# A change to a kernel

A Trainium2 kernel in raw Bass. Each change is traced through the code before it is run; then its result is given, and at the end why.

## The inputs

From the reference program:

~~~python
kernel_name = 'mk_gnn_preln_d2_gnn_r32_5d701c'
~~~

The reference program's inputs, by name, type and shape:

~~~text
x: float32 [3125, 160]
src: int32 [53125]
dst: int32 [53125]
edge_attr_16: float32 [53125, 16]
edge_attr_4: float32 [53125, 4]
node_vec1: float32 [3125, 1]
L0_gnn_gamma_s: float32 [64]
L0_gnn_beta_s: float32 [64]
L0_gnn_gamma_v: float32 [32]
L0_gnn_Ws_src: float32 [64, 64]
L0_gnn_Wv_src: float32 [32, 32]
L0_gnn_Ws_dst: float32 [64, 64]
L0_gnn_Wv_dst: float32 [32, 32]
L0_gnn_W_rbf: float32 [16, 224]
L0_gnn_W_alpha: float32 [96, 64]
L0_gnn_alpha_dot: float32 [1, 4, 16]
L0_gnn_Ws_val: float32 [96, 64]
L0_gnn_Wv_val: float32 [128, 32]
L0_gnn_Wg: float32 [64, 32]
L0_gnn_w2_ss: float32 [64]
L0_gnn_w2_sv: float32 [64]
L0_gnn_w2_vs: float32 [32]
L0_gnn_w2_vv0: float32 [32]
L0_gnn_w2_vv1: float32 [32]
L0_gnn_Ws_vlin: float32 [96, 64]
L0_gnn_Wv_vlin: float32 [128, 32]
L0_gnn_Wps: float32 [64, 64]
L0_gnn_Wpv: float32 [32, 32]
L1_gnn_wm000: float32 [64, 1, 64]
L1_gnn_wm011: float32 [64, 1, 32]
L1_gnn_wm101: float32 [32, 1, 32]
L1_gnn_wm110: float32 [32, 1, 64]
L1_gnn_lm0: float32 [64, 64]
L1_gnn_lm1: float32 [32, 32]
L1_gnn_wu000: float32 [64, 64, 64]
L1_gnn_wu011: float32 [64, 32, 32]
L1_gnn_wu101: float32 [32, 64, 32]
L1_gnn_wu110: float32 [32, 32, 64]
L1_gnn_lu0: float32 [64, 64]
L1_gnn_lu1: float32 [32, 32]
~~~

## The kernel

This version passes the check below. Parts that the changes do not touch are left out, as marked.

~~~python
from contextlib import ExitStack
import concourse.bass as bass
from concourse import mybir
F32 = mybir.dt.float32
BF16 = mybir.dt.bfloat16
F16 = mybir.dt.float16
I32 = mybir.dt.int32
ALU = mybir.AluOpType
ACT = mybir.ActivationFunctionType
AX = mybir.AxisListType
N, E = 3125, 53125
CS, CV = 64, 32
D = CS + 3 * CV
H = 4
# ... lines 15 to 18 left out
T = 4
# ... lines 20 to 29 left out
Q = 128
EP = 53248
GE = EP // (T * Q)
WE = T * Q
TB = 8 * T
# ... lines 35 to 37 left out
Y_AT, R_AT, DST_AT, POS_AT, RANK_AT = 2, 6, 23, 24, 25
HI, LO = 49, 64
# ... lines 40 to 59 left out
class Event:
    def __init__(self, sem, per):
        self.sem, self.per = sem, per
    def value(self, g, k=None):
        return g.number(self.per, self.per if k is None else k + 1)
class Ring:
    def __init__(self, sems, per):
        self.sems, self.per = sems, per
    def of(self, g):
        return self.sems[g.off % len(self.sems)]
# ... lines 70 to 72 left out
class Group:
    def __init__(self, i, off, stride=2, end=G):
        self.i, self.off, self.stride, self.end = i, off, stride, end
        self.b = off % 2
    def back(self, n):
        return Group(self.i, self.off - n, self.stride, self.end)
    def ahead(self, n):
        return self.back(-n)
    def number(self, per, plus=0):
        return self.i * (self.stride * per) + (self.off * per + plus)
    def exists(self):
        return not (isinstance(self.i, int) and not 0 <= self.off < self.end)
def wait(eng, event, g, k=None):
    if not g.exists():
        return
    if isinstance(event, Ring):
        eng.wait_ge(event.of(g), event.value(g))
    else:
        eng.wait_ge(event.sem, event.value(g, k))
class Count:
    def __init__(self, sem, step=1):
        self.sem, self.step, self.n = sem, step, 0
# ... lines 95 to 98 left out
    def wait(self, eng, n=None):
        eng.wait_ge(self.sem, self.n if n is None else n)
def build(nc, x, src, dst, edge4, edges, dst_at, w, out):
    ctx = ExitStack()
    with ctx:
# ... lines 104 to 106 left out
        def sem(name):
            stage_of["sems"].append(stage_of["ctx"].enter_context(nc.semaphore(name)))
            return stage_of["sems"][-1]
# ... lines 110 to 121 left out
        def event(name, per=1):
            return Event(sem(name), per)
        def pair(name, per):
            return Ring([sem(f"{name}_even"), sem(f"{name}_odd")], per)
        def ring(name, n, per):
            return Ring([sem(f"{name}_{k}") for k in range(n)], per)
# ... lines 128 to 137 left out
        ps = ctx.enter_context(nc.psum_tensor("ps", [128, 8, 512], F32))
        xs = sb("xs", [P, NT, D])
        hs = sb("hs", [P, NT, D])
        ident = sb("ident", [128, 128])
        before = sb("before", [128, 128])
        first_row = sb("first_row", [128, 128])
        places = sb("places", [128, 128])
        after = sb("after", [HI, HI])
# ... lines 146 to 153 left out
        def part(width, dt=F32):
            a = cut["at"]
            cut["at"] = a + width
            assert cut["at"] <= 41000, cut["at"]
            v = room[:, a:a + width]
            return v if dt == F32 else v.bitcast(dt)
# ... lines 160 to 165 left out
        n_out = part(2 * D)[0:P].rearrange("p (k c) -> p k c", k=2)
        gam, gam_v = part(2 * CS), part(1)
        wA, wB = part(256), part(64)
        zero_row = part(SW)[0:P]
        places_i = part(128, I32)
        node_end = cut["at"]
        cut["at"] = 0
        e_pay = [part(T * PAY).rearrange("p (t c) -> p t c", t=T) for _ in range(4)]
        g_src = [part(T * D) for _ in range(2)]
        g_dst = [part(T * D) for _ in range(2)]
        outer = [part(T * 64).rearrange("p (t c) -> p t c", t=T) for _ in range(2)]
        feat = part(T * 256).rearrange("p (t c) -> p t c", t=T)
        oT = part(WE // 2)
        fT = [part(WE) for _ in range(2)]
        prod = [part(WE) for _ in range(5)]
        xv = part(WE)
        rl = part(WE)
        sg = part(WE)
# ... lines 184 to 191 stand in the diff
        ex_all = part(H * TB)
        ex = ex_all.rearrange("p (h t) -> p h t", h=H)
        vx = [part(T * SW).rearrange("p (t c) -> p t c", t=T) for _ in range(2)]
        local = [part(T * Q).rearrange("p (t e) -> p t e", t=T) for _ in range(2)]
        rows = [part(SW) for _ in range(8)]
        b_logit, b_rank = part(128), part(128)
        b_gap = part(129)
        b_fore, b_back = part(128), part(128)
        b_row = part(512)[0:1]
        b_link = part(129)[0:1]
        b_one = part(128)[0:1]
        b_step = part(128)[0:1]
        b_end = part(H * (TB + 1))[0:1].rearrange("p (h t) -> p h t", h=H)
        b_start = part(H * (TB + 1))[0:1].rearrange("p (h t) -> p h t", h=H)
        b_into = part(2 * H * TB)[0:1].rearrange("p (k c) -> p k c", k=2)
        b_rest = part(H)[0:1]
        b_slots = part(NTILE, I32)[0:1]
        b_was = part(1)[0:1]
        b_carry = part(2)
        b_max = part(128)
        place = part(TB)
# ... lines 213 to 220 left out
        wLr = part(H)
# ... lines 222 to 283 left out
        def settle(eng, k):
            eng.sem_inc(settled[k], 1)
# ... lines 286 to 305 left out
        pays_loaded, pays_placed = ring("pays_loaded", 4, 16), kept_ring("pays_placed", 4, 16 * T)
# ... lines 307 to 332 left out
        with nc.Block() as block:
            @block.sync
            def _(sp):
                rows_v = edges.rearrange("(p c) w -> p (c w)", p=Q)
                def load(g):
                    wait(sp, pays_placed, g.back(4))
                    sp.dma_start(s_pay[g.off % 4].rearrange("p t c -> p (t c)"),
                                 rows_v[:, bass.ds(g.number(T * PAY), T * PAY)]).then_inc(pays_loaded.of(g), 16)
# ... lines 341 to 382 left out
                for h in range(H):
                    a = w["alpha_dot"][0, h, :].rearrange("(a o) -> a o", o=1)
                    for r in (0, CS):
                        ld(wLr[r + h * CS // H:r + (h + 1) * CS // H, h:h + 1], a)
# ... lines 387 to 406 left out
                def store_rows(n):
                    wait(sp, projection_kept, n)
                    settle(sp, 1)
                    for k, table in enumerate((src_rows, dst_rows)):
                        rows = table[0:N, :].rearrange("(p j) c -> p j c", p=P)[:, bass.ds(n.number(1), 1), :]
# ... lines 412 to 415 left out
                def clear_rows(g):
# ... lines 417 to 427 left out
                    for table, width in [(proj_rows, PW)] + [(t, D) for t in aggs]:
                        sp.dma_start(table.rearrange("(p j) c -> p j c", p=P)[:, bass.ds(n.number(1), 1), :],
# ... lines 430 to 443 left out
            def _(pool):
# ... lines 445 to 448 left out
                nc.gpsimd.memset(ident[:, :], 0.0).then_inc(pool_step, 1)
# ... lines 450 to 460 left out
                nc.gpsimd.affine_select(out=ident[:, :], in_=ident[:, :], compare_op=ALU.not_equal, fill=1.0,
# ... lines 462 to 482 left out
                def body(g):
                    q = g.off % 4
                    wait(pool, pos_made, g)
                    settle(pool, 0)
                    for t in range(T):
                        nc.gpsimd.indirect_dma_start(in_order, bass.IndirectOffsetOnAxis(ap=s_pos[q][:, t:t + 1], axis=0),
                                                     s_pay[q][:, t, :], None).then_inc(pays_placed.of(g), 16)
# ... lines 490 to 493 left out
            def _(dve):
# ... lines 495 to 498 left out
                dv(nc.vector.tensor_copy(ident16, ident[:, :]))
# ... lines 500 to 507 left out
                def hots(c):
                    wait(dve, many_added, c.back(2))
                    v = many[c.b]
                    for o, at, n in ((v[:, 0:16 * HI], hi, HI), (v[:, 16 * HI:], lo, LO)):
                        nc.vector.tensor_tensor(o.rearrange("p (t c) -> p t c", t=16),
                                                at[:, bass.ds(c.number(16), 16)].unsqueeze(2).broadcast_to([Q, 16, n]),
# ... lines 514 to 557 left out
                def norms(j):
# ... lines 559 to 566 left out
                    if g == 8:
                        spot = lambda ins: ins.then_inc(spots_made, 1)
                        last, last_i = n_spot[:, 0:LO], n_spot_i[:, 0:LO]
                        spot(nc.vector.scalar_tensor_tensor(last, n_base[:, 0:LO], -1.0, n_hist, ALU.add, ALU.add))
                        dve.wait_ge(spots_made, 1)
                        spot(nc.vector.tensor_copy(last_i, last))
# ... lines 573 to 616 left out
                def group_hots(n):
# ... lines 618 to 620 left out
                    for o, at, c in ((s_hi[b], hi, HI), (s_lo[b], lo, LO)):
                        nc.vector.tensor_tensor(o, at[:, bass.ds(n.number(T), T)].unsqueeze(2).broadcast_to([Q, T, c]),
# ... lines 623 to 644 left out
                def body(j):
                    if j.ahead(1).exists():
# ... lines 647 to 663 left out
                mul(wLr[0:64, :], 0.2)
                mul(wLr[64:128, :], 0.8)
# ... lines 666 to 676 left out
            def _(act):
# ... lines 678 to 705 left out
                def project(n, u):
                    if u == 0:
# ... lines 708 to 710 left out
                        nc.scalar.activation(n_tile, nn[:, bass.ds(n.number(1), 1), :].rearrange("p o c -> p (o c)"), ACT.Copy
# ... lines 712 to 717 left out
                    if u == 3:
                        wait(act, projected, n)
                        if n.back(1).exists():
                            act.wait_ge(rows_stored_n, n.number(32))
# ... lines 722 to 729 left out
                def body(j):
# ... lines 731 to 735 left out
                    if j.back(1).exists():
# ... lines 737 to 749 left out
            def _(pe):
# ... lines 751 to 766 left out
                def project(n, u):
                    if u == 0:
                        wait(pe, nn_taken, n)
                        wait(pe, projection_kept, n.back(1))
                        settle(pe, 2)
                        nc.tensor.transpose(ps[:, 7, 0:P], n_tile[:, 0:128], ident[0:P, 0:P]).then_inc(nodes_turned.sem, 1)
                        nc.tensor.transpose(ps[0:32, 7, 128:128 + P], n_tile[:, 128:D], ident[0:P, 0:P]).then_inc(nodes_turned.sem, 1)
# ... lines 774 to 781 left out
                tr = nc.tensor.transpose
                mm = nc.tensor.matmul
                counts = ps[0:HI, 4, 0:T * LO]
                pe.wait_ge(starts_made, 1)
                mm(counts, ident[0:HI, 0:HI], n_start.rearrange("p t c -> p (t c)"), start=True, stop=True).then_inc(counts_set, 1)
                pe.wait_ge(counts_set, 9)
                def body(j):
# ... lines 789 to 791 left out
                    for t in range(T):
                        ins = tr(ps[:, b, t * Q:(t + 1) * Q], s_pay[q][:, t, DST_AT:DST_AT + 1].broadcast_to([Q, Q]), ident[:, :])
# ... lines 794 to 796 left out
                    settle(pe, 2)
                    for t in range(T):
                        ins = tr(ps[0:HI, 2 + b, t * Q // 2:(t + 1) * Q // 2].bitcast(BF16), s_hi[b][:, t, :], ident16)
# ... lines 800 to 802 left out
                    for t in range(T):
                        ins = mm(counts[:, LO * t:LO * (t + 1)], s_hi[b][:, t, :], s_lo[b][:, t, :], start=False, stop=True,
# ... lines 805 to 808 left out
                    for t in range(T):
                        mm(ps[:, 5 + b, 2 * LO * t:2 * LO * (t + 1)], s_hiT[b][:, t * Q:(t + 1) * Q], s_snap[b][:, t, :],
                           start=True, stop=True).then_inc(looked_up.sem, 1)
                sort_steps(pe, body)
        end_stage()
        begin_stage()
        places_cleared = sem("places_cleared")
        edges_loaded = ring("edges_loaded", 4, 16)
        nodes_gathered = kept_ring("nodes_gathered", 2, 2 * T * 16)
        outer_built = event("outer_built")
        feat_added, feat_dup = event("feat_added"), event("feat_dup")
        outer_turned, outer_kept = event("outer_turned"), event("outer_kept")
        f_turned, f_kept = event("f_turned", 2), event("f_kept", 2)
        l_made, prod_made = event("l_made", 5), event("prod_made", 5)
        x_made, v_made, xv_kept = event("x_made"), event("v_made"), event("xv_kept", 3)
        g_made, tg_made, sg_made = event("g_made"), event("tg_made"), event("sg_made", 2)
        gv_made = event("gv_made")
        lg_made, lg_kept = event("lg_made"), event("lg_kept", 2)
        us_made, u_made, zeroed = event("us_made"), event("u_made", T), event("zeroed")
        t0_made, comb, folded = event("t0_made", 4 * T), event("comb", 4 * T), event("folded")
# ... lines 829 to 835 stand in the diff
        rest_exp = event("rest_exp")
        carried, carry_kept = event("carried"), event("carry_kept")
        rest_step, fin_step, place_made = event("rest_step", 2), event("fin_step", 5), event("place_made")
        ex_ready, ex_turned, ex_kept = event("ex_ready"), event("ex_turned"), event("ex_kept")
        late_step = event("late_step", 2)
        ends_loaded, links_made, ends_at = sem("ends_loaded"), sem("links_made"), sem("ends_at")
        def steps(eng, body):
            for j in range(3):
                body(Group(0, j))
            with eng.Fori(0, (G - 5) // 2) as i:
                for u in range(2):
                    body(Group(i, u + 3))
            for j in range(G - 2, G + 1):
                body(Group(0, j))
        def halves(j):
            return j.exists(), j.back(1).exists()
        def edge_steps(eng, body):
            for j in range(16):
                body(Group(0, j, 8, GE))
# ... lines 855 to 859 left out
        def batch_of(j):
            s = Group(j.i, j.off // 8 - 1, 1, NBATCH)
            return s if j.off % 8 == 0 and s.exists() else None
        def batch_in(k):
            return Group(k.i, k.off // 8, 1, NBATCH)
        with nc.Block() as block:
            @block.sync
            def _(sp):
                def load(g):
                    q = g.off % 4
                    for event in (nodes_gathered, comb, t0_made, outer_built, lg_kept):
                        wait(sp, event, g.back(4))
                        settle(sp, 1)
                    sp.dma_start(e_pay[q], in_order[bass.ds(g.number(WE), WE), :].rearrange("(t p) c -> p t c", p=Q)
                                 ).then_inc(edges_loaded.of(g), 16)
                def store(k):
                    s = batch_in(k)
                    wait(sp, late_step, s)
                    settle(sp, 1)
                    u = k.off % 8
                    at = [sp.value_load(b_slots[0:1, bass.ds(k.number(T, t), 1)], min_val=0, max_val=N + NTILE) for t in range(T)]
                    for t in range(T):
                        wait(sp, rows_kept, k, t)
                        settle(sp, 1)
                        if t or k.back(1).exists():
                            sp.wait_ge(rows_stored, k.number(16 * T, 16 * t))
                            settle(sp, 1)
# ... lines 887 to 890 left out
                ld = lambda a, b: weights3_loaded(sp.dma_start(a, b, allow_slow_non_contiguous=True))
                ends = in_order.rearrange("(t e) w -> t e w", e=Q)
                for e, col, row in ((0, first_col, first_4), (Q - 1, last_col, last_4)):
                    of = ends[:, e, RANK_AT]
                    sp.dma_start(col, of.rearrange("(c p) -> p c", p=TP), allow_slow_non_contiguous=True).then_inc(ends_loaded, 16)
                    sp.dma_start(row, of.partition_broadcast(H), allow_slow_non_contiguous=True).then_inc(ends_loaded, 16)
                ld(rank_at, ranks[0:N].rearrange("(p j) -> p j", p=P))
                ld(spot_at, spots[0:N].rearrange("(p j) -> p j", p=P))
                ld(wPs[SC:SC + CS, 0:CS], w["Wps"])
                for k, (t, r, c) in enumerate(((wPs, V0, CS), (wPs, V1, CS + CV), (wPv, 0, 0))):
                    ld(t[r:r + CV, c:c + CV], w["Wpv"])
                m = {n: w[n].rearrange("u o w -> (u o) w") for n in ("wm000", "wm011", "wm101", "wm110")}
                ld(wMA[SC:SC + CS, 0:CV], m["wm011"])
                ld(wMA[SC:SC + CS, CV:CV + CS], w["lm0"])
                ld(wMA[SC:SC + CS, CV + 128:CV + 128 + CS], m["wm000"])
                for k, r in enumerate((V0, V1)):
                    ld(wMA[r:r + CV, CV + CS + k * CV:CV + CS + (k + 1) * CV], w["lm1"])
                    ld(wMA[r:r + CV, CV + 128 + CS + k * CV:CV + 128 + CS + (k + 1) * CV], m["wm101"])
# ... lines 909 to 920 stand in the diff
            def _(pool):
                nc.gpsimd.memset(room[:, keep_at:keep_at + 640 + 2 * CV], 0.0).then_inc(cleared3, 1)
                nc.gpsimd.memset(sg, 0.0).then_inc(places_cleared, 1)
                nc.gpsimd.memset(b_gap, 0.0).then_inc(places_cleared, 1)
                nc.gpsimd.memset(b_link, 0.0).then_inc(places_cleared, 1)
                nc.gpsimd.memset(b_end, LOW).then_inc(places_cleared, 1)
                nc.gpsimd.memset(b_start, LOW).then_inc(places_cleared, 1)
                nc.gpsimd.memset(b_was, LOW).then_inc(places_cleared, 1)
                nc.gpsimd.memset(rank0s[:, 0:1], 0.0).then_inc(places_cleared, 1)
                pool.wait_ge(places_cleared, 7)
                def gather(g):
                    b, q = g.b, g.off % 4
                    wait(pool, edges_loaded, g)
                    wait(pool, feat_added, g.back(2))
                    settle(pool, 0)
                    for t in range(T):
                        for to, table, c in ((g_src, src_rows, 0), (g_dst, dst_rows, 1)):
                            nc.gpsimd.indirect_dma_start(to[b][:, t * D:(t + 1) * D], None, table,
                                                         bass.IndirectOffsetOnAxis(ap=e_pay[q][:, t, c:c + 1].bitcast(I32), axis=0)
                                                         ).then_inc(nodes_gathered.of(g), 16)
                gather(Group(0, 0, 8, GE))
                gather(Group(0, 1, 8, GE))
                def body(j):
                    n = j.ahead(2)
                    if n.exists():
# ... lines 946 to 948 left out
            def _(dve):
# ... lines 950 to 984 left out
                    nc.vector.tensor_tensor(by_tile(prod[k]),
                                            ps[:, at:at + 2, 256 * half:256 * half + 256].rearrange("p b (i e) -> p b i e", i=2),
                                            by_tile(fT[f]), ALU.mult).then_inc(prod_made.sem, 1)
                def hot_places(k):
                    wait(dve, place_made, batch_in(k))
                    wait(dve, sm_made, k.back(2))
                    u = k.off % 8
                    nc.vector.tensor_tensor(local[k.b], places[:, :].unsqueeze(1).broadcast_to([Q, T, Q]),
                                            place[:, T * u:T * u + T].unsqueeze(2).broadcast_to([Q, T, Q]),
                                            ALU.is_equal).then_inc(local_made.sem, 1)
                def weigh(k):
                    b, u = k.b, k.off % 8
                    wait(dve, ex_kept, batch_in(k))
                    wait(dve, sm_made, k.back(2))
                    e = ex[:, :, T * u:T * u + T].rearrange("p h t -> p t h")
                    for a, n in HEADS:
                        nc.vector.tensor_tensor(
                            vx[b][:, :, a:a + H * n].rearrange("p t (h a) -> p t h a", h=H),
# ... lines 1003 to 1010 stand in the diff
                    nc.vector.tensor_tensor_scan(b_fore, b_gap[:, 0:Q], b_logit, LOW, ALU.add, ALU.max).then_inc(scanned.sem, 1)
                    nc.vector.tensor_tensor_scan(b_back[:, ::-1], b_gap[:, Q:0:-1], b_logit[:, ::-1], LOW, ALU.add, ALU.max
                                                 ).then_inc(scanned.sem, 1)
                def scan_batch(s):
                    fore, back, lead, tail = (b_row[:, 128 * k:128 * k + 128] for k in range(4))
                    heads = lambda v: v.rearrange("p (h t) -> p h t", h=H)
                    step = lambda ins: ins.then_inc(row_step.sem, 1)
                    wait(dve, ends_kept, s)
                    wait(dve, carried, s.back(1))
                    wait(dve, row_step, s.back(1))
                    step(nc.vector.tensor_tensor(b_link[:, 1:128], tail[:, 0:127], lead[:, 1:128], ALU.subtract))
                    wait(dve, row_step, s, 0)
                    step(nc.vector.tensor_tensor(heads(b_link[:, 0:128])[:, :, 0], b_was.broadcast_to([1, H]),
                                                 heads(lead)[:, :, 0], ALU.subtract))
                    step(nc.vector.tensor_tensor(b_one, lead, tail, ALU.subtract))
                    wait(dve, row_step, s, 2)
                    step(nc.vector.tensor_tensor(b_step, b_link[:, 0:128], b_one, ALU.add))
                    step(nc.vector.tensor_copy(b_was, tail[:, TB - 1:TB]))
                    wait(dve, row_step, s, 3)
                    for h in range(H):
                        step(nc.vector.tensor_tensor_scan(b_end[:, h, 1:TB + 1], heads(b_step)[:, h], heads(fore)[:, h],
# ... lines 1032 to 1034 left out
                    for h in range(H):
                        step(nc.vector.tensor_tensor_scan(b_start[:, h, TB - 1::-1], heads(b_one)[:, h, ::-1],
                                                          heads(back)[:, h, ::-1], LOW, ALU.add, ALU.max))
                    wait(dve, row_step, s, 13)
                    step(nc.vector.tensor_tensor(heads(b_into[:, 0]), b_end[:, :, 0:TB], heads(b_link[:, 0:128]), ALU.add))
                    step(nc.vector.tensor_tensor(heads(b_into[:, 1]), b_start[:, :, 1:TB + 1], heads(b_link[:, 1:129]), ALU.add))
# ... lines 1041 to 1047 left out
                def maxima(s):
                    wait(dve, carry_kept, s)
                    wait(dve, ends_turned, s)
                    nc.vector.tensor_tensor_scan(b_fore, b_gap[:, 0:Q], b_logit, b_carry[:, 0:1], ALU.add, ALU.max).then_inc(fin_step.sem, 1)
                    nc.vector.tensor_tensor_scan(b_back[:, ::-1], b_gap[:, Q:0:-1], b_logit[:, ::-1], b_carry[:, 1:2],
                                                 ALU.add, ALU.max).then_inc(fin_step.sem, 1)
                    wait(dve, fin_step, s, 1)
                    wait(dve, ex_turned, s.back(1))
                    nc.vector.tensor_tensor(b_max, b_fore, b_back, ALU.max).then_inc(fin_step.sem, 1)
                    wait(dve, fin_step, s, 2)
                    nc.vector.tensor_tensor(b_max, b_logit, b_max, ALU.subtract).then_inc(fin_step.sem, 1)
                    nc.vector.tensor_copy(b_end[:, :, 0], b_end[:, :, TB]).then_inc(fin_step.sem, 1)
                def places_in(s, k):
                    wait(dve, spread_kept, s)
                    wait(dve, local_made, k)
                    nc.vector.tensor_tensor(place, rank, rank0s[:, bass.ds(s.number(TB, 1), TB)], ALU.subtract).then_inc(place_made.sem, 1)
                def next_rows(s):
                    step = lambda ins: ins.then_inc(late_step.sem, 1)
                    first = rank0s[:, bass.ds(s.number(TB, 1), TB)]
                    at = bass.ds(s.number(TB), TB)
                    step(nc.vector.tensor_tensor(b_slots[:, at], first[0:1], tile_row[:, at], ALU.add))
                    step(nc.vector.tensor_copy(rank0s_i[0:1, bass.ds(s.number(TB), TB)], first[0:1]))
                def body(j):
                    new, old = halves(j)
                    g, n, k, s = j.back(1), j.ahead(1), j.back(LAG), batch_of(j)
                    if batch_of(g):
                        next_rows(batch_of(g))
                    later = k.ahead(1)
# ... lines 1076 to 1082 stand in the diff
                        nc.vector.memset(ht[g.off % 8][:, :, V0:V0 + 2 * CV], 0.0).then_inc(zeroed.sem, 1)
                    if new:
                        wait(dve, x_made, j.back(1))
                        wait(dve, v_made, j.back(1))
                        product(j, 0)
                        product(j, 1)
                    if old:
                        for t, c in SUMS[0:8]:
                            combine(g, t, c)
                    if new:
                        product(j, 2)
                        product(j, 3)
                        product(j, 4)
                    if old:
                        for t, c in SUMS[8:16]:
                            combine(g, t, c)
                        wait(dve, comb, g)
                        v = ht[g.off % 8][:, :, V0:V0 + 2 * CV]
                        nc.vector.tensor_tensor(v, v, ht[g.off % 8][:, :, D:HW], ALU.add).then_inc(folded.sem, 1)
# ... lines 1102 to 1104 left out
                    if n.exists():
                        features(n)
                        radial(n)
                    if later.exists():
# ... lines 1109 to 1133 left out
            def _(act):
                def keep(out_, in_, ev, scale=1.0):
                    nc.scalar.activation(out_, in_, ACT.Copy, scale=scale).then_inc(ev.sem, 1)
                def double(j):
                    wait(act, feat_added, j)
                    wait(act, f_turned, j.back(1))
                    keep(feat[:, :, D:D + 96].rearrange("p t (k c) -> p t k c", k=3),
                         feat[:, :, V2:V2 + 32].unsqueeze(2).broadcast_to([Q, T, 3, CV]), feat_dup)
                def keep_row(k, t):
                    if not k.exists():
                        return
                    u = k.off % 8
                    wait(act, sm_made, k, t)
                    if k.back(2).exists():
                        act.wait_ge(rows_stored, k.back(2).number(16 * T, 16 * (t + 1)))
                    keep(rows[(T * u + t) % 8], ps[:, 7, 0:SW], rows_kept)
                act.wait_ge(places_cleared, 7)
                def body(j):
                    new, old = halves(j)
                    g, k, s = j.back(1), j.back(LAG), batch_of(j)
                    if new:
                        wait(act, outer_turned, j)
                        wait(act, l_made, j.back(1))
                        keep(oT, ps[:, O_BANK, 0:WE // 2], outer_kept)
                    if s:
# ... lines 1159 to 1165 stand in the diff
                        wait(act, f_turned, j, 0)
                        wait(act, prod_made, j.back(1))
                        keep(fT[0], ps[:, F_BANK[0], :], f_kept)
                    keep_row(k, 0)
                    if old:
                        wait(act, vx_made, g.back(8))
                        wait(act, us_made, g)
                        h = ht[g.off % 8]
                    for t in range(T):
                        if t == 2 and new:
                            wait(act, f_turned, j, 1)
                            keep(fT[1], ps[:, F_BANK[1], :], f_kept)
                        if old:
                            for c, to, at, n in ((0, SC, 0, CS), (1, D, CS, CV), (2, D + CV, CS, CV), (3, V2, CS, CV)):
                                nc.scalar.activation(h[:, t, to:to + n], ps[:, 2, t * 96 + at:t * 96 + at + n], ACT.Copy,
                                                     scale=e_pay[g.off % 4][:, t, Y_AT + c:Y_AT + c + 1]).then_inc(t0_made.sem, 1)
                    keep_row(k, 1)
                    if s:
                        wait(act, ends_turned, s)
                        wait(act, row_step, s.back(1))
                        keep(b_row, ps[0:1, 7, :], ends_kept)
                    if new:
# ... lines 1188 to 1191 left out
                        keep(xv[64:128, :], ps[64:128, 2, :], xv_kept)
                    keep_row(k, 2)
                    if new:
                        keep(rl[0:64, :], ps[0:64, 2, :], xv_kept)
                        nc.scalar.activation(rl[64:128, :], ps[0:64, 2, :], ACT.Relu).then_inc(xv_kept.sem, 1)
                        wait(act, xv_kept, j, 0)
                        wait(act, us_made, j.back(1))
                        nc.scalar.activation(sg[64:128, :], xv[64:128, :], ACT.Tanh, scale=0.5).then_inc(sg_made.sem, 1)
                    if s:
                        wait(act, rest_step, s)
                        wait(act, carried, s.back(1))
                        settle(act, 3)
                        nc.scalar.activation(handed[:, bass.ds(s.number(1), 1), :].rearrange("p s h -> p (s h)"), b_rest, ACT.Exp
                                             ).then_inc(rest_exp.sem, 1)
                        wait(act, carried, s)
                        keep(b_carry, ps[:, 7, 0:2], carry_kept)
                    if new:
                        wait(act, g_made, j)
                        wait(act, gv_made, j.back(1))
                        nc.scalar.activation(tg[:, :], ps[0:96, 6, :], ACT.Tanh, scale=0.5).then_inc(tg_made.sem, 1)
                        wait(act, lg_made, j)
# ... lines 1213 to 1219 stand in the diff
                        nc.scalar.activation(sg[64:128, :], sg[64:128, :], ACT.Copy, bias=1.0).then_inc(sg_made.sem, 1)
                    keep_row(k, 3)
                    if s:
                        wait(act, fin_step, s, 3)
                        nc.scalar.activation(b_max, b_max, ACT.Exp).then_inc(ex_ready.sem, 1)
                        wait(act, ex_turned, s)
                        wait(act, vx_made, k)
                        keep(ex_all, ps[:, 7, 0:128], ex_kept)
                    if j.ahead(1).exists():
                        double(j.ahead(1))
                double(Group(0, 0, 8, GE))
                edge_steps(act, body)
            @block.tensor
            def _(pe):
                tr = nc.tensor.transpose
                mm = nc.tensor.matmul
                def weights_of(j, k):
                    if k == 0:
# ... lines 1238 to 1244 left out
                    for b in range(2):
                        ins = mm(ps[:, at + b, 256 * half:256 * half + 256], wL[k][64 * b:64 * b + 64, :], oT[64 * b:64 * b + 64, :],
                                 start=True, stop=True)
                    ins.then_inc(l_made.sem, 1)
                def scalars_terms(g):
                    wait(pe, sg_made, g)
                    wait(pe, lg_kept, g, 0)
                    for t in range(T):
                        ins = mm(ps[:, 2, t * 96:(t + 1) * 96], sg[:, t * Q:(t + 1) * Q], wUs, start=True, stop=True)
                    ins.then_inc(us_made.sem, 1)
                def vectors_terms(g, t):
# ... lines 1256 to 1260 left out
                    mm(ps[:, U_BANK[t], 0:UW], gv[:, t * Q:(t + 1) * Q], wUg[0:96, :], start=True, stop=True).then_inc(u_made.sem, 1)
                def sum_rows(k, t, s):
                    if not k.exists():
# ... lines 1264 to 1267 left out
                        wait(pe, rows_kept, k.back(1))
                    else:
                        wait(pe, rows_kept, k, t - 1)
                    if s and t < 3:
                        wait(pe, (spread_kept, spread_kept, ends_kept)[t], s)
                    elif s:
                        wait(pe, carry_kept, s)
                    mm(ps[:, 7, 0:SW], local[k.b][:, t, :], vx[k.b][:, t, :], start=True, stop=True).then_inc(sm_made.sem, 1)
                def body(j):
                    new, old = halves(j)
                    g, k, s = j.back(1), j.back(LAG), batch_of(j)
                    if new:
                        wait(pe, outer_built, j)
                        wait(pe, prod_made, j.back(1))
                        settle(pe, 2)
                        for t in range(0, T, 2):
                            ins = tr(ps[:, O_BANK, t * 64:t * 64 + 128], outer[j.b][:, t:t + 2, :].rearrange("p t c -> p (t c)"),
                                     ident[:, :])
                        ins.then_inc(outer_turned.sem, 1)
# ... lines 1287 to 1293 stand in the diff
                        wait(pe, feat_added, j)
                        for t in range(T):
                            ins = tr(ps[:, F_BANK[0], t * Q:(t + 1) * Q], feat[:, t, 0:128], ident[:, :])
                        ins.then_inc(f_turned.sem, 1)
                    sum_rows(k, 0, s)
                    if old:
                        scalars_terms(g)
                    if new:
                        wait(pe, outer_kept, j)
                        weights_of(j, 0)
                        weights_of(j, 1)
                        wait(pe, feat_dup, j)
                        for t in range(T):
                            ins = tr(ps[:, F_BANK[1], t * Q:(t + 1) * Q], feat[:, t, 128:256], ident[:, :])
                        ins.then_inc(f_turned.sem, 1)
                    if old:
                        vectors_terms(g, 0)
                        vectors_terms(g, 1)
                    if new:
# ... lines 1313 to 1316 left out
                    if s:
                        wait(pe, rows_kept, k, 1)
                        wait(pe, scanned, s)
                        for p, col in enumerate((b_fore[:, Q - 1:Q], b_back[:, 0:1], b_rank[:, 0:1], b_rank[:, Q - 1:Q])):
                            ins = tr(ps[0:1, 7, 128 * p:128 * p + 128], col, ident[:, :])
# ... lines 1322 to 1325 left out
                    sum_rows(k, 2, s)
                    if new:
                        wait(pe, t0_made, g)
                        wait(pe, prod_made, j)
                        mm(ps[:, 2, :], wX0, prod[0], start=True, stop=False)
                        mm(ps[:, 2, :], wX4, prod[4], start=False, stop=True).then_inc(x_made.sem, 1)
                        mm(ps[0:96, 5, :], wV4, prod[4], start=True, stop=True)
                        for p in range(3):
                            ins = mm(ps[32 * p:32 * p + 32, 5, :], wV[p], prod[1 + p], start=False, stop=True,
                                     skip_group_check=True)
                        ins.then_inc(v_made.sem, 1)
                    if s:
                        wait(pe, rows_kept, k, 2)
                        wait(pe, row_step, s)
                        for p in range(2):
                            ins = mm(ps[:, 7, p:p + 1], b_into[:, p], first_row[0:1, 0:1], start=True, stop=True)
                        ins.then_inc(carried.sem, 1)
                    if new:
                        wait(pe, xv_kept, j, 0)
# ... lines 1345 to 1352 stand in the diff
                        wait(pe, ex_ready, s)
                        wait(pe, rows_kept, k)
                        tr(ps[:, 7, 0:128], b_max, ident[:, :]).then_inc(ex_turned.sem, 1)
                pe.wait_ge(places_cleared, 7)
                edge_steps(pe, body)
        end_stage()
        cut["at"] = 0
        total = part(NT * SW)[0:P].rearrange("p (j c) -> p j c", j=NT)
        scratch_at = cut["at"]
        scratch = part(NT * D)[0:P].rearrange("p (j c) -> p j c", j=NT)
        top = part(NT * H)[0:P].rearrange("p (j h) -> p j h", j=NT)
        agg_rows = part(NT * D)[0:P].rearrange("p (j c) -> p j c", j=NT)
        h1_at = cut["at"]
        h1_rows = part(NT * D)[0:P].rearrange("p (j c) -> p j c", j=NT)
        stage3 = part(NT * PW)[0:P].rearrange("p (j c) -> p j c", j=NT)
        stat3 = part(8 * NT)[0:P].rearrange("p (k j) -> p k j", k=8)
        aA, aB = [part(128) for _ in range(2)], [part(128) for _ in range(2)]
        assert cut["at"] <= keep_at
        middle_at = cut["at"]
# ... lines 1372 to 1404 left out
        with nc.Block() as block:
# ... lines 1406 to 1442 left out
            def _(dve):
# ... lines 1444 to 1491 left out
                nc.vector.tensor_copy(link_4.rearrange("p (s t) -> p s t", t=TB)[:, 1:, 0], ps[0:H, 0, 1:NBATCH]).then_inc(factors_made, 1)
# ... lines 1493 to 1560 left out
            def _(pe):
                def turn_rows(n):
# ... lines 1563 to 1570 left out
                    nc.tensor.transpose(ps[:, g.b, 0:P], rows[:, 0:128], ident[0:P, 0:P]).then_inc(rows_turned.sem, 1)
                    nc.tensor.transpose(ps[0:32, g.b, 128:128 + P], rows[:, 128:D], ident[0:P, 0:P]).then_inc(rows_turned.sem, 1)
# ... lines 1573 to 1597 left out
                for k, (a, e) in enumerate(((0, 128), (128, SW))):
                    for c in range(4):
                        nc.tensor.transpose(ps[0:e - a, 5 + k, TP * c:TP * c + TP], last_rows[:, c, a:e], ident[0:TP, 0:TP]
                                            ).then_inc(lasts_turned, 1)
                pe.wait_ge(given_made, 4)
                for c in range(4):
                    for k, (a, e) in enumerate(((0, 128), (128, SW))):
                        bank, at = (7, c * SW) if c < 3 else (0, 0)
                        nc.tensor.transpose(ps[0:TP, bank, at + a:at + e], given_on[k][:, TP * c:TP * c + TP],
                                            ident[0:e - a, 0:e - a]).then_inc(given_turned, 1)
# ... lines 1608 to 1642 left out
        m_loaded, wins_loaded = ring("m_loaded", 4, 16), ring("wins_loaded", 4, 16 * T)
# ... lines 1644 to 1661 left out
        with nc.Block() as block:
            @block.sync
            def _(sp):
                def load(g):
                    q = g.off % 4
                    for event in (m_combined, m_firsts_made, vec_made, m_read):
                        wait(sp, event, g.back(4))
                        settle(sp, 1)
                    sp.dma_start(m_pay[q], in_order[bass.ds(g.number(WE), WE), :].rearrange("(t p) c -> p t c", p=Q)
                                 ).then_inc(m_loaded.of(g), 16)
                    at = [sp.value_load(rank0s_i[0:1, bass.ds(g.number(T, t), 1)], min_val=0, max_val=N) for t in range(T)]
                    for t in range(T):
                        sp.dma_start(m_win[q][:, t, :], proj_rows[bass.ds(at[t], Q), :]).then_inc(wins_loaded.of(g), 16)
# ... lines 1675 to 1687 left out
                def body(j):
                    n = j.ahead(2)
                    if n.exists():
# ... lines 1691 to 1693 left out
            def _(pool):
                nc.gpsimd.memset(room[:, w5_at:w5_end], 0.0).then_inc(cleared5, 1)
                def body(j):
                    k = j.back(2)
                    if not k.exists():
# ... lines 1699 to 1701 left out
                    for t in range(T):
                        wait(pool, m_kept, k, t // 2)
                        wait(pool, m_scattered[t], k.back(1))
                        settle(pool, 0)
# ... lines 1706 to 1712 left out
            def _(dve):
                nc.vector.tensor_copy(ident_b, ident[:, :]).then_inc(idents_made, 1)
                nc.vector.tensor_copy(ident_h, ident[:, :]).then_inc(idents_made, 1)
                def prepare(j):
# ... lines 1717 to 1720 left out
                    nc.vector.tensor_tensor(m_rel[b], m_pay[q][:, :, RANK_AT], rank0s[:, bass.ds(j.number(T, 1), T)],
# ... lines 1722 to 1770 left out
                def body(j):
# ... lines 1772 to 1777 left out
                    if j.ahead(1).exists():
# ... lines 1779 to 1788 left out
            def _(pe):
                def spread(j, col, identity, ev):
# ... lines 1791 to 1819 left out
                def body(j):
# ... lines 1821 to 1824 left out
                    if new:
                        wait(pe, m_prepared, j)
                        wait(pe, m_masked, j.back(1))
                        spread(j, m_rel[j.b], ident_b, rank_spread)
                    if k.exists():
# ... lines 1830 to 1832 left out
                    if new:
                        wait(pe, lt_made, j)
                        spread(j, m_src[j.b], ident_h, src_spread)
                    if k.exists():
# ... lines 1837 to 1840 left out
            def _(act):
# ... lines 1842 to 1855 left out
                def keep(k, p):
                    wait(act, m_summed, k, p)
                    for t in (2 * p, 2 * p + 1):
                        wait(act, m_scattered[t], k.back(2))
                    nc.scalar.activation(m_msg[k.b][:, 2 * p:2 * p + 2, :], ps[:, 1, 0:2 * D].rearrange("p (t c) -> p t c", t=2),
                                         ACT.Copy).then_inc(m_kept.sem, 1)
                def body(j):
# ... lines 1863 to 1872 left out
                    if k.exists():
                        keep(k, 0)
# ... lines 1875 to 1877 left out
                    if k.exists():
                        keep(k, 1)
# ... lines 1880 to 1924 left out
        with nc.Block() as block:
# ... lines 1926 to 2055 left out
            def _(act):
# ... lines 2057 to 2061 left out
                for r in (0, 64):
                    nc.scalar.activation(both[r:r + CS, :], ident[r:r + CS, r:r + CS], ACT.Copy).then_inc(both_made, 1)
# ... lines 2064 to 2066 left out
                def keep(out_, in_, ev):
                    nc.scalar.activation(out_, in_, ACT.Copy).then_inc(ev.sem, 1)
                def lift(j):
                    wait(act, q_started, tile(j - 1))
                    keep(ps[0:P, 6, 0:CS], x0a0[:, j, 0:CS], lifted)
                    keep(ps[0:P, 6, CS:CS + CV], x1[:, j, 0:CV], lifted)
                def keep_cat(j):
# ... lines 2074 to 2076 left out
                    keep(catx[j % 2], ps[:, 4 + n.b, 0:2 * P], kept)
                def keep_quad(j, k):
# ... lines 2079 to 2081 left out
                    keep(qT[(QUADS * j + k) % 3], ps[:, 4 + n.b, 0:W], kept)
# ... lines 2083 to 2088 left out
                for j in range(NT):
                    c = j // NJ + 1
                    if j % NJ == NJ - 1 and c < NBLOCK:
                        act.wait_ge(sums_added[c - 1], 16 * (T - 1))
                        agg, n = tab_sum[c % 2], slice(NJ * c, NJ * c + NJ)
                        keep(x0a0[:, n, CS:2 * CS], agg[:, :, 0:CS], cats_made)
                        for k in range(3):
                            keep(a1x1[:, n, k, 0:CV], agg[:, :, CS + k * CV:CS + (k + 1) * CV], cats_made)
# ... lines 2097 to 2103 left out
                    keep(sumT, ps[:, 7, 0:P], sum_kept)
                    wait(act, tile_made, tile(j))
                    keep(outs[:, j, :], ps[0:P, 7, 256:256 + D], tile_kept)
            @block.tensor
            def _(pe):
# ... lines 2109 to 2111 left out
                def turn_cat(j):
# ... lines 2113 to 2116 left out
                    nc.tensor.transpose(ps[:, 4 + n.b, 0:P], x0a0[:, j, :], ident[0:P, 0:P])
                    nc.tensor.transpose(ps[:, 4 + n.b, P:2 * P], x1_all[:, at:at + 128], ident[0:P, 0:P]).then_inc(turned.sem, 1)
                def turn_quad(j, k):
# ... lines 2120 to 2125 left out
                    for c in range(4):
                        at = 128 * (4 * k + c)
                        ins = nc.tensor.transpose(ps[:, 4 + n.b, c * P:(c + 1) * P], q[:, at:at + 128], ident[0:P, 0:P])
# ... lines 2129 to 2204 left out
~~~

## The check

Each version is built for the chip and then run in the instruction-level simulator with its race detector on. The run must end, and the outputs must be finite and agree with the reference within bounds. A version can fail by a data race, a semaphore race, a deadlock, NaN or inf, wrong values, a read of memory that it has not written, or a refusal by the build. The simulator fills memory that was never written with NaN and refuses most reads of bytes that still belong to an earlier tile.

## Change 1, to the kernel above

~~~diff
--- before.py
+++ after.py
@@ -184,8 +184,7 @@
         tg = part(WE)[0:96]
         gv = part(WE)[0:96]
         ht = [part(T * HW).rearrange("p (t c) -> p t c", t=T) for _ in range(8)]
-        logit_all = part(H * TB)
-        logit = logit_all.rearrange("p (h t) -> p h t", h=H)
+        logit_rows = [part(Q) for _ in range(2)]
         rank_all = part(H * TB)
         ranks_of = rank_all.rearrange("p (h t) -> p h t", h=H)
         rank = rank_all[:, 0:TB]
@@ -829,7 +828,8 @@
         vx_made, local_made = event("vx_made", 5), event("local_made")
         sm_made, rows_kept = event("sm_made", T), event("rows_kept", T)
         rows_stored = sem("rows_stored")
-        spread, spread_kept = event("spread"), event("spread_kept", 3)
+        spread, spread_kept = event("spread"), event("spread_kept", 2)
+        logits_moved = ring("logits_moved", 2, 16 * T)
         scanned = event("scanned", 3)
         ends_turned, ends_kept = event("ends_turned"), event("ends_kept")
         row_step = event("row_step", 16)
@@ -909,12 +909,23 @@
                     ld(wMA[r:r + CV, CV + 256 + k * CS:CV + 256 + (k + 1) * CS], m["wm110"])
                 for at, v in ((0, w["lm1"]), (CV, m["wm101"]), (2 * CV, m["wm110"])):
                     ld(wMB[0:CV, at:at + v.shape[-1]], v)
+                def move_logits(j):
+                    u = j.off % 8
+                    if u == 0:
+                        wait(sp, fin_step, batch_in(j).back(1), 3)
+                        settle(sp, 1)
+                    wait(sp, lg_kept, j, 0)
+                    settle(sp, 1)
+                    for t in range(T):
+                        sp.dma_start(b_logit[T * u + t:128:TB, :], logit_rows[j.b][32 * t:32 * t + H, :]).then_inc(logits_moved.of(j), 16)
                 def body(j):
                     n, k = j.ahead(3), j.back(LAG)
                     if n.exists():
                         load(n)
                     if k.exists():
                         store(k)
+                    if j.exists():
+                        move_logits(j)
                 edge_steps(sp, body)
                 sp.wait_ge(rows_stored, 16 * T * GE)
             @block.gpsimd
@@ -1003,8 +1014,10 @@
                             ht[u][:, :, a:a + H * n].rearrange("p t (h a) -> p t h a", h=H),
                             e.unsqueeze(3).broadcast_to([Q, T, H, n]), ALU.mult).then_inc(vx_made.sem, 1)
                     nc.vector.tensor_copy(vx[b][:, :, D:SW], e).then_inc(vx_made.sem, 1)
-                def scan_tiles(s):
+                def scan_tiles(s, last):
                     wait(dve, spread_kept, s)
+                    wait(dve, logits_moved, last.back(1))
+                    wait(dve, logits_moved, last)
                     wait(dve, fin_step, s.back(1))
                     nc.vector.tensor_tensor(b_gap[:, 1:Q], b_rank[:, 0:Q - 1], b_rank[:, 1:Q], ALU.subtract).then_inc(scanned.sem, 1)
                     wait(dve, scanned, s, 0)
@@ -1076,7 +1089,7 @@
                     if batch_of(g) and k.exists():
                         weigh(k)
                     if s:
-                        scan_tiles(s)
+                        scan_tiles(s, g)
                         places_in(s, k)
                     if old:
                         wait(dve, vx_made, g.back(8))
@@ -1159,7 +1172,6 @@
                         wait(act, spread, s)
                         wait(act, fin_step, s.back(1))
                         wait(act, late_step, s.back(1))
-                        keep(b_logit, ps[:, 7, 0:128], spread_kept)
                         keep(b_rank, ps[:, 7, 128:256], spread_kept, -LOW)
                         keep(rank0s[:, bass.ds(s.number(TB, 1), TB)], ps[:, 7, 256:256 + TB], spread_kept)
                     if new:
@@ -1213,7 +1225,8 @@
                         if s:
                             wait(act, place_made, s)
                         u = j.off % 8
-                        keep(logit[:, :, T * u:T * u + T], ps[:, 2, 0:T * H].rearrange("p (t h) -> p h t", t=T), lg_kept)
+                        wait(act, logits_moved, j.back(2))
+                        keep(logit_rows[j.b], ps[:, 2, 0:Q], lg_kept)
                         keep(ranks_of[:, :, T * u:T * u + T],
                              e_pay[j.off % 4][:, :, RANK_AT].unsqueeze(1).broadcast_to([Q, H, T]), lg_kept)
                         wait(act, sg_made, j, 0)
@@ -1287,7 +1300,6 @@
                     if s:
                         wait(pe, rows_kept, k.back(1))
                         wait(pe, lg_kept, g)
-                        tr(ps[:, 7, 0:128], logit_all, ident[:, :])
                         tr(ps[:, 7, 128:256], rank_all, ident[:, :])
                         mm(ps[:, 7, 256:256 + TB], first_row[:, :], rank, start=True, stop=True).then_inc(spread.sem, 1)
                     if new:
@@ -1345,8 +1357,9 @@
                         wait(pe, prod_made, j)
                         mm(ps[0:96, 6, :], wG[64:128, :], xv[64:128, :], start=True, stop=True).then_inc(g_made.sem, 1)
                         wait(pe, xv_kept, j)
+                        settle(pe, 2)
                         for t in range(T):
-                            ins = mm(ps[:, 2, t * H:(t + 1) * H], rl[:, t * Q:(t + 1) * Q], wLr, start=True, stop=True)
+                            ins = mm(ps[32 * t:32 * t + H, 2, 0:Q], wLr, rl[:, t * Q:(t + 1) * Q], start=True, stop=True)
                         ins.then_inc(lg_made.sem, 1)
                     sum_rows(k, 3, s)
                     if s:
~~~

### Trace

1. The hunks in order.
- `logit_all`/`logit` (128 words) become two `logit_rows` of Q=128 words each.
- `spread_kept` drops from 3 to 2 per batch, and the ring `logits_moved` (2 semaphores, 64 per group) is added.
- SP gains `move_logits`: four SBUF-to-SBUF DMAs per group into `b_logit`.
- `scan_tiles` takes `last` and gains two waits, and its call passes `g`.
- ACT loses the `b_logit` copy from bank 7.
- ACT copies `ps[:, 2, 0:Q]` to `logit_rows[j.b]` after a wait on `logits_moved`.
- PE loses the transpose of `logit_all`.
- PE writes logits to `ps[32t:32t+4, 2, 0:128]`, with operands swapped and a `settle(pe, 2)` in front.

2. Layout. The old column in `logit_all` was h*32 + (4u+t), and its transpose put that column on partition h*32 + 4u + t of `b_logit`. The new matmul gives wLr.T @ rl, so row h of quadrant t holds head h for the 128 edges of tile t. The DMA takes rows 32t..32t+3 to `b_logit[T*u+t:128:TB]`. For u=0, t=0 these are 0, 32, 64, 96. For u=3, t=2 they are 14, 46, 78, 110. For u=7, t=3 they are 31, 63, 95, 127. Each side is [4, 128], and one batch covers 8*4*4 = 128 rows once each. The values land where the transpose put them.

3. Operand legality. `wLr` is [128, 4], so M=4 and K=128. `rl[:, t*Q:(t+1)*Q]` is the moving operand with N=128. The outputs start at partitions 0, 32, 64 and 96, which the Trainium skill's page on TensorE names as the column tile starts. All four start at row tile 0, so the different-row-tile collision does not arise. In the DMA the partition stride of 32 is in dim 0 and the later dim stays within a row, which is the form the DMA page requires. Source and destination are both F32, so HWDGE need not cast.

4. Does ACT read unwritten PSUM? `keep(logit_rows[j.b], ps[:, 2, 0:Q], lg_kept)` covers partitions 4..31 of each quadrant, which the logit matmuls skip. In the same group `mm(ps[:, 2, :], wX0, prod[0], ...)` and its partner wrote all 128 partitions and 512 columns, so those rows hold finite x values. `start=True` clears written-bits and not data. The DMA never moves the extra rows.

5. Bank 2 order. The logit matmuls follow `wait(pe, xv_kept, j)`, so every ACT copy from bank 2 for x is complete. ACT's `wait(act, lg_made, j)` precedes its read; the increment sits on the last of four matmuls, and matmuls complete in order. The next writer, `scalars_terms(g)`, has `wait(pe, lg_kept, g, 0)`, value 2g+1, which is the logit copy. The order closes on both sides.

6. Reuse of `logit_rows`. Group 0 fills slot 0, group 1 slot 1, and group 2 slot 0 again after `wait(act, logits_moved, j.back(2))`, i.e. all 64 increments of group 0. Groups 0 and 1 skip the wait through `exists()`. Group 103 waits for 101. `Ring.value` is in an omitted line; `edges_loaded`, another `Ring` in these same steps, takes its counts from it.

7. Can increments of two groups mix on one semaphore? Group j's DMAs follow `wait(sp, lg_kept, j, 0)`, and that copy followed the full count of j-2. Groups j and j-1 use different semaphores. Four DMAs inside one group share one, but only the sum of 64 is awaited. The DMA page's warning about a partly filled count therefore has no case here.

8. Does the scan see all eight groups? At j=8, last=7, DVE waits for groups 6 and 7. Group 5 finished before ACT wrote group 7, group 4 before group 6, and so on back to 0 and 1. At j=104, g=103 and batch 12 is less than NBATCH=13 (GE=104 over 8); the waits cover 102 and 103. No completion is left unobserved at the end of the stage.

9. Overwrite of `b_logit` while it is read. At u=0, SP waits `fin_step` of the preceding batch with index 3, four increments in: two scans, the max, then `tensor_tensor(b_max, b_logit, b_max, ALU.subtract)`. That is the last reader of `b_logit`; the fifth increment is the `b_end` copy. Between the scans and that reader DVE waits on `fin_step` 1 and 2. The earlier scans in `scan_tiles` are covered by `scanned` to PE, then `ends_turned` back to DVE. For j=8 the value is 4; for j=16 it is 9. For u=1..7 the issue follows the u=0 wait on SP's own stream. No reader is left exposed.

10. Deadlock. SP at body 8 does load(11), then blocks in `move_logits(8)` until DVE finishes the subtract in body 8. That needs `carry_kept` and `ends_turned` of body 8. ACT in body 8 waits `logits_moved` of group 6, served in SP body 6. DVE's `scan_tiles` needs group 7, served in SP body 7. SP body 7 needs load(10), which waits on group 6's combine in DVE body 7. It does not need DVE body 8. load(11) waits for comb of group 7, made in DVE body 8 after the scan, whose input was already moved. While SP is blocked, payloads up to group 11 are issued, and body 8's ACT needs at most rows stored for k-2. At body 9 ACT needs group 7 only. No cycle forms; the final body 104 issues no move.

11. Renumbered `spread_kept`. ACT now has two `keep` calls on it, for `b_rank` and `rank0s`, matching per=2. The printed waits (`sum_rows`, `places_in`, `scan_tiles`) carry no index, so they ask for the full 2 per batch. PE's removed transpose took only its write of bank 7 columns 0:128; `spread` still sits on the final matmul, and both PE waits ahead of it stay.

12. Weights and rank. The `wLr` load is unchanged. `ranks_of` keeps its `place_made` guard. `logit_rows` is written by ACT before any DMA reads it, and all 128 rows of `b_logit` are written before the first scan.

13. Space grows by 128 words, 512 bytes per partition, against a cap of 41000 words whose full sum lies partly in omitted lines. Two semaphores are added; their total is likewise not printed.

14. Weighing. The riskiest new access is the DMA into `b_logit` at the start of a batch, closed by `wait(sp, fin_step, batch_in(j).back(1), 3)`; the slot reuse is closed by the ACT wait on `j.back(2)`. The remaining doubt is in omitted lines (ring values, space, hidden uses of the old names). The forecast is that the version should pass.

Verdict before the run: it passes the check (chance of passing: 85 in 100).

### Result

The version passed the check. It also gave the right result on a Trainium2 chip.

## Why change 1 passed

A near version failed with a semaphore race:

~~~text
SemaphoreRace: Activation (I-10585) waits for semaphore $200 logits_moved >= 64, which can be met by SP (I-2933) (incremented it to 16), SP (I-2934) (incremented it to 32), SP (I-2935) (incremented it to 48), SP (I-2936) (incremented it to 64) and also by SP (I-2950) (incremented it to 80), SP (I-2951) (incremented it to 96), SP (I-2952) (incremented it to 112), SP (I-2953) (incremented it to 128): on hardware the wait may pass after either.
~~~

From that version to this one:

~~~diff
--- before.py
+++ after.py
@@ -830,5 +830,5 @@
         rows_stored = sem("rows_stored")
         spread, spread_kept = event("spread"), event("spread_kept", 2)
-        logits_moved = sem("logits_moved")
+        logits_moved = ring("logits_moved", 2, 16 * T)
         scanned = event("scanned", 3)
         ends_turned, ends_kept = event("ends_turned"), event("ends_kept")
@@ -914,8 +914,9 @@
                     if u == 0:
                         wait(sp, fin_step, batch_in(j).back(1), 3)
+                        settle(sp, 1)
                     wait(sp, lg_kept, j, 0)
                     settle(sp, 1)
                     for t in range(T):
-                        sp.dma_start(b_logit[T * u + t:128:TB, :], logit_rows[j.b][32 * t:32 * t + H, :]).then_inc(logits_moved, 16)
+                        sp.dma_start(b_logit[T * u + t:128:TB, :], logit_rows[j.b][32 * t:32 * t + H, :]).then_inc(logits_moved.of(j), 16)
                 def body(j):
                     n, k = j.ahead(3), j.back(LAG)
@@ -1014,7 +1015,8 @@
                             e.unsqueeze(3).broadcast_to([Q, T, H, n]), ALU.mult).then_inc(vx_made.sem, 1)
                     nc.vector.tensor_copy(vx[b][:, :, D:SW], e).then_inc(vx_made.sem, 1)
-                def scan_tiles(s):
+                def scan_tiles(s, last):
                     wait(dve, spread_kept, s)
-                    dve.wait_ge(logits_moved, s.number(8 * T * 16, 8 * T * 16))
+                    wait(dve, logits_moved, last.back(1))
+                    wait(dve, logits_moved, last)
                     wait(dve, fin_step, s.back(1))
                     nc.vector.tensor_tensor(b_gap[:, 1:Q], b_rank[:, 0:Q - 1], b_rank[:, 1:Q], ALU.subtract).then_inc(scanned.sem, 1)
@@ -1088,5 +1090,5 @@
                         weigh(k)
                     if s:
-                        scan_tiles(s)
+                        scan_tiles(s, g)
                         places_in(s, k)
                     if old:
@@ -1224,6 +1226,5 @@
                             wait(act, place_made, s)
                         u = j.off % 8
-                        if j.back(2).exists():
-                            act.wait_ge(logits_moved, j.back(2).number(16 * T, 16 * T))
+                        wait(act, logits_moved, j.back(2))
                         keep(logit_rows[j.b], ps[:, 2, 0:Q], lg_kept)
                         keep(ranks_of[:, :, T * u:T * u + T],
~~~

The weak place is ACT's reuse of `logit_rows[j.b]`. Group 2 overwrites slot 0, so ACT must know that group 0's four DMAs have landed while group 1's may still be in flight.

The near version counted both groups on one semaphore. Its message shows `logits_moved >= 64` met by I-2933 to I-2936 (16 to 64) and also by I-2950 to I-2953 (80 to 128), likely groups 0 and 1. The deciding rule is on the Trainium skill's page "DMA: Bandwidth & Descriptors": when DMAs in flight share a semaphore, a later one's increments can fill the count of an earlier one, so each in-flight slot needs its own.

`ring("logits_moved", 2, 16 * T)` with `.then_inc(logits_moved.of(j), 16)` gives even and odd groups separate semaphores. The next group on the same one is j+2. SP issues its DMAs after `wait(sp, lg_kept, j, 0)`, and ACT makes that copy only after `wait(act, logits_moved, j.back(2))`.

DVE waits on `last.back(1)` and `last`, which covers both semaphores. The next batch's increments are held back by `wait(sp, fin_step, batch_in(j).back(1), 3)`, which also protects `b_logit` until its subtract has finished. The near version on a chip: not run.

The trace in hindsight. The forecast was right. Steps 6 and 7 decided it: separate semaphores, and an ACT copy that gates group j's DMAs on group j-2's full count. Step 7 did not trace DVE's waits against the next batch's increments; the `fin_step` wait quoted in step 9 closes that.

Step 10 is false in "the final body 104 issues no move". Batch 0 is first scanned in body 8, so `LAG` is at least 8, and group 103 as `k` needs body 111 or later. Bodies from 104 on still issue no move.

`Ring.value` in step 6 and the space and semaphore totals in step 13 rested on left-out lines; the pass settles that the build accepts them and the waits give correct results.

To carry over. When a double-buffered DMA step signals completion, check whether the next group's DMAs can be in flight on the same semaphore while an earlier group's count is awaited. Then find the wait that holds back the next user of each semaphore: for every engine that waits on it, the next increments must be ordered after that engine's wait or after the increments that the wait counted.
